# A change to a kernel

A Trainium2 kernel in raw Bass. Each change is traced through the code before it is run; then its result is given, and at the end why.

## The inputs

From the reference program:

~~~python
kernel_name = 'mk_early_fusion_d1_tok_img256_r4_bab89b'
~~~

The reference program's inputs, by name, type and shape:

~~~text
x: float32 [16, 3, 224, 224]
txt: float32 [16, 512, 64]
L0_tok_W_embed: float32 [192, 64]
L0_tok_b_embed: float32 [64]
L0_tok_W_gcn: float32 [3, 64, 64]
L0_tok_b_gcn: float32 [3, 64]
L0_tok_W_out: float32 [64, 64]
L0_tok_b_out: float32 [64]
L0_tok_edge_index: int32 [2, 3024]
L0_attn_kw1: float32 [64, 64]
L0_attn_kb1: float32 [64]
L0_attn_kw2: float32 [32, 64]
L0_attn_kb2: float32 [32]
L0_attn_qw1: float32 [64, 64]
L0_attn_qb1: float32 [64]
L0_attn_qw2: float32 [32, 64]
L0_attn_qb2: float32 [32]
L0_attn_vw: float32 [64, 64]
L0_attn_vb: float32 [64]
L0_ffn_gate_w: float32 [64, 8]
L0_ffn_gate_b: float32 [8]
L0_ffn_w1: float32 [8, 64, 256]
L0_ffn_b1: float32 [8, 256]
L0_ffn_w2: float32 [8, 256, 64]
L0_ffn_b2: float32 [8, 64]
~~~

## The kernel

This version passes the check below. Parts that the changes do not touch are left out, as marked.

~~~python
import concourse.bass as bass
from concourse import mybir
from contextlib import ExitStack
F32 = mybir.dt.float32
F16 = mybir.dt.float16
I32 = mybir.dt.int32
ALU = mybir.AluOpType
ACT = mybir.ActivationFunctionType
AX = mybir.AxisListType
P = 128
BATCH = 16
PAIRS = BATCH // 2
D = 64
GRID = 28
PATCH = 8
CHANNELS = 3
SIDE = GRID * PATCH
NODES = GRID * GRID
# ... lines 19 to 21 left out
LAYERS = 3
PHASES = 32
EXPERTS = 8
# ... lines 25 to 30 left out
NODE_CHUNK, NODE_CHUNKS = 112, NODES // 112
TEXT_CHUNK, TEXT_CHUNKS = 128, TEXT // 128
CHUNKS = NODE_CHUNKS + TEXT_CHUNKS
ROWS = 2 * CHUNKS
GROUPS = [(0, 4, 112, 0), (4, 7, 112, 448), (7, 11, 128, 784)]
# ... lines 36 to 41 left out
ROW = 132
ROW_H, ROW_PRB, ROW_TOK = D, 2 * D, 2 * D + 1
NOWHERE = 1 << 20
TILE = 120
TILES = CAPACITY // TILE
STEP_TILES = 3
STEPS = TILES // STEP_TILES
STEP_COLS = STEP_TILES * TILE
EXPERT_PAIRS = EXPERTS // 2
BLANK_ROWS = 9
SLOTS = 3
# ... lines 53 to 59 stand in the diff
FFN_LOOP_STEPS = 21
_widths = [("ident", P), ("causal", P), ("position", NODES), ("nodes", NODES), ("rnorm", CHUNKS),
           ("expert_less_8", EXPERTS), ("slot_base", EXPERTS), ("carry", EXPERTS * ROWS), ("token", ROWS),
           ("fold", 1), ("sin_scale", 1), ("sin_bias", 1)]
CONST = {}
_at = 0
for _n, _w in _widths:
    CONST[_n] = (_at, _at + _w)
    _at += _w
CONST_COLS = _at
def first_token(chunk):
    return chunk * NODE_CHUNK if chunk < NODE_CHUNKS else NODES + (chunk - NODE_CHUNKS) * TEXT_CHUNK
def tokens_in(chunk):
    return NODE_CHUNK if chunk < NODE_CHUNKS else TEXT_CHUNK
def later(step, k):
    ep, i, u = step
    i, u = i + (u + k) // SLOTS, (u + k) % SLOTS
    if isinstance(i, int) and i >= TURNS:
# ... lines 78 to 87 left out
        self.eng, self.sem, self.base, self.n = eng, sem, 0, 0
    def done(self, ins):
        self.n += 1
        ins.then_inc(self.sem, 1)
# ... lines 92 to 95 left out
def build(nc, d):
    ctx = ExitStack()
    with ctx:
        def sb(name, shape, dt=F32):
            return ctx.enter_context(nc.sbuf_tensor("sb_" + name, shape, dt))
        def sem(name):
            return ctx.enter_context(nc.semaphore(name))
# ... lines 103 to 105 left out
        def cst(name, p=P):
            return const[0:p, CONST[name][0]:CONST[name][1]]
# ... lines 108 to 110 left out
        embed_w = sb("embed_w", [96, 4, P])
        gcn_w = sb("gcn_w", [P, LAYERS, P])
        out_w = sb("out_w", [P, P])
        q1_w, k1_w, v_w = sb("q1_w", [P, P]), sb("k1_w", [P, P]), sb("v_w", [P, P])
        q2_w, k2_w = sb("q2_w", [P, P]), sb("k2_w", [P, P])
        gate_w = sb("gate_w", [P, 2 * EXPERTS])
        bias = sb("bias", [P, 8])
        b1_col = sb("b1_col", [P, EXPERTS, 2])
        out_b, v_b = sb("out_b", [P, 2, D]), sb("v_b", [P, 2, D])
        gate_b = sb("gate_b", [P, 2, EXPERTS])
# ... lines 121 to 123 left out
        adj = sb("adj", [NODE_CHUNK, NODE_CHUNKS, NODES])
        pos_b = sb("pos_b", [P, NODES])
        image = sb("image", [96, GRID, SIDE])
        hT = sb("hT", [P, NODES])
        hw = sb("hw", [NODE_CHUNK, NODE_CHUNKS, P])
# ... lines 129 to 152 left out
        nodes16 = hT[:, 0:NODES // 2].bitcast(F16)
# ... lines 154 to 161 left out
        diag = phk_tok[0:NODE_CHUNK, 0:NODE_CHUNKS, 0:NODE_CHUNK]
        blank = phk[0:TILE, 0:BLANK_ROWS * ROW]
        def flat(t, p, n):
            names = "abc"[0:len(t.shape) - 1]
            v = t[:, :] if len(names) == 1 else t[tuple([slice(None)] * len(t.shape))].rearrange(
# ... lines 167 to 170 left out
                       .rearrange("p (v n r) -> p v n r", v=2, r=ROW - D) for u in range(SLOTS)]
        xT = [t[:, 0:STEP_COLS] for t in (xnT, h1q, h1k)]
        mid = [flat(t, P, 4 * STEP_COLS).rearrange("p (v h n) -> p v h n", v=2, h=2) for t in (phq_pad, v_pad, masked)]
        y_work = [flat(t, TILE, 2 * STEP_TILES * D).rearrange("p (v n d) -> p v n d", v=2, d=D)
                  for t in (tq, tk, phq, phk)]
        y_out = [flat(h0, TILE, CHUNKS * P)[:, 384 * u:384 * u + 384].rearrange("p (v n d) -> p v n d", v=2, d=D)
                 for u in range(SLOTS)]
        y_token = [sb(f"y_token{u}", [TILE, 2 * STEP_TILES], I32) for u in range(SLOTS)]
        TB, HB, YB = 7, [0, 1, 2, 3], [4, 5]
        bank = [ctx.enter_context(nc.psum_tensor(f"bank{i}", [P, 512], F32)) for i in range(8)]
        A, X, S, R = [0, 1], [2, 3, 4], [5, 6], 7
# ... lines 182 to 188 stand in the diff
        text_loaded = sem("text_loaded")
        zeroed = sem("zeroed")
        blank_ready = sem("blank_ready")
        blank_written = sem("blank_written")
        dve_steps = sem("dve_steps")
        hot_ready = sem("hot_ready")
        hot_used = sem("hot_used")
        setup_steps = sem("setup_steps")
        counts_filled, counts_drained = sem("counts_filled"), sem("counts_drained")
        degree_filled = sem("degree_filled")
        diag_ready = sem("diag_ready")
        dinv_filled = sem("dinv_filled")
        far_ready, far_filled, far_known = sem("far_ready"), sem("far_filled"), sem("far_known")
        adj_ready = sem("adj_ready")
# ... lines 203 to 224 left out
        def att_fill(q, use):
            if use == "xn2T":
                if isinstance(q, int) and q == PAIRS - 1:
                    return PAIRS * len(ATT_USES) - 1
                return (q + 1) * len(ATT_USES) + ATT_USES.index(use) - 1
            at = ATT_USES.index(use)
            if at > ATT_USES.index("xn2T") or not (isinstance(q, int) and q == 0):
                at -= 1
            return q * len(ATT_USES) + at
        def att_filled(eng, q, use, g):
            eng.wait_ge(filled[X[g]], att_fill(q, use) + 1)
        def att_free(eng, q, use, g):
            eng.wait_ge(drained[X[g]], att_fill(q, use) + 1)
        def att_drained(eng, q, use, g):
            eng.wait_ge(drained[X[g]], att_fill(q, use) + 2)
        def tok_filled(eng, p, use, h):
            eng.wait_ge(filled[A[h]], p * len(TOK_USES) + TOK_USES.index(use) + 1)
        def tok_free(eng, p, use, h):
            eng.wait_ge(drained[A[h]], p * len(TOK_USES) + TOK_USES.index(use) + 1)
        def score_filled(eng, q, f):
            eng.wait_ge(filled[S[f % 2]], q * 3 + f // 2 + 1)
        def score_free(eng, q, f):
            eng.wait_ge(drained[S[f % 2]], q * 3 + f // 2 + 1)
        def score_drained(eng, q, f):
            eng.wait_ge(drained[S[f % 2]], q * 3 + f // 2 + 2)
        def route_filled(eng, r, use):
            eng.wait_ge(filled[R], r * 2 + use + 1)
        def route_free(eng, r, use):
            eng.wait_ge(drained[R], r * 2 + use + 1)
        def route_drained(eng, r, use):
            eng.wait_ge(drained[R], r * 2 + use + 2)
        def score_view(f, n):
            return bank[S[f % 2]][0:n, :].rearrange("p (k n) -> p k n", n=P)[:, :, 0:n]
        NEAR_WINDOWS = [(max(s - 1, 0) * NODE_CHUNK, min(s + 2, NODE_CHUNKS) * NODE_CHUNK) for s in range(NODE_CHUNKS)]
        HALVES = [(0, 4, 0, 448), (4, 7, 448, 336)]
        @block.sync
        def _(sp):
            sp.dma_start(const[:, :], d["constants"]).then_inc(consts_loaded, 16)
            sp.dma_start(edges_i[:, :, :], d["edge_index"].rearrange("t (p c) -> p t c", p=EDGE_P))\
                .then_inc(edges_loaded, 16)
            def load_image(p):
                for s in range(2):
                    for b in range(2):
                        for c in range(CHANNELS):
                            row = 48 * s + 24 * b + 8 * c
                            src = d["x"][bass.ds(p * 2 + b, 1), c].rearrange("o (g i) w -> i (o g) w", i=PATCH)
                            sp.dma_start(image[row:row + PATCH, :, 0:SIDE - s], src[:, :, s:SIDE])\
                                .then_inc(image_loaded, 16)
            def load_text(p):
                for b in range(2):
                    src = d["txt"][bass.ds(p * 2 + b, 1)].rearrange("o (t p) d -> p (o t) d", p=TEXT_CHUNK)
                    sp.dma_start(h0[:, NODE_CHUNKS:, b, :], src).then_inc(text_loaded, 16)
            def store_h1(q):
                for b in range(2):
                    dst = d["out"][bass.ds(q * 2 + b, 1)]
                    src = rows[:, :, ROW_H:ROW_H + D].rearrange("p (c b) d -> p c b d", b=2)[:, :, b, :]
                    sp.dma_start(dst[:, 0:NODES].rearrange("o (c p) d -> p (o c) d", p=NODE_CHUNK),
                                 src[0:NODE_CHUNK, 0:NODE_CHUNKS]).then_inc(h1_written, 16)
                    sp.dma_start(dst[:, NODES:L].rearrange("o (c p) d -> p (o c) d", p=TEXT_CHUNK),
                                 src[:, NODE_CHUNKS:]).then_inc(h1_written, 16)
            sp.wait_ge(zeroed, 1)
            w = d["W_embed"].rearrange("(c i m s) h -> s c i m h", c=CHANNELS, i=PATCH, s=2)
            for s in range(2):
# ... lines 288 to 315 stand in the diff
            load_image(1)
            sp.wait_ge(zeroed, 3)
            for e in range(EXPERTS):
                at = D * (e % 2)
                sp.dma_start(w1[at:at + D, e // 2, e % 2, :], d["w1"][e]).then_inc(expert_w_loaded, 16)
                sp.dma_start(w2[:, e, :, 0:D], d["w2"][e].rearrange("(h f) d -> f h d", h=2))\
                    .then_inc(expert_w_loaded, 16)
                sp.dma_start(b1_col[:, e, :], d["b1"][e].rearrange("(h f) -> f h", h=2),
                             allow_slow_non_contiguous=True).then_inc(expert_w_loaded, 16)
                sp.dma_start(b2_row[:, e, :], d["b2"][e].partition_broadcast(P)).then_inc(expert_w_loaded, 16)
            def turn(p, r):
                if not (isinstance(p, int) and p == PAIRS - 1):
                    sp.wait_ge(filled[A[1]], p * len(TOK_USES) + 1)
                    load_image(p + 1)
                sp.wait_ge(h0_kept, p)
                load_text(p)
                if r is not None:
                    sp.wait_ge(slots_ready, r + 1)
                    sp.wait_ge(h1_in_rows, r + 1)
                    store_h1(r)
            turn(1, None)
            with sp.Fori(2, PAIRS - 1) as p:
                turn(p, p - 2)
            turn(PAIRS - 1, PAIRS - 3)
            for r in (PAIRS - 2, PAIRS - 1):
                sp.wait_ge(slots_ready, r + 1)
                sp.wait_ge(h1_in_rows, r + 1)
                store_h1(r)
            sp.wait_ge(rows_scattered, PAIRS * ROWS * 16)
# ... lines 345 to 349 left out
            def load_xn(step):
                for v in range(2):
                    sp.dma_start(expert_xn[step[2]][:, :, v, :], expert_tiles(step, v)[:, :, 0:D])\
                        .then_inc(expert_xn_loaded[step[2]], 16)
            def load_rows(step):
                for v in range(2):
                    sp.dma_start(expert_rows[step[2]][:, v, :, :], expert_tiles(step, v)[:, :, D:ROW])\
                        .then_inc(rows_loaded[step[2]], 16)
            def load_ahead(step):
                if later(step, SLOTS):
                    sp.wait_ge(filled[TB], BASE[TB] + number(step) + 1)
                    load_xn(later(step, SLOTS))
                if later(step, 1):
                    sp.wait_ge(y_ready, number(step) - 1)
# ... lines 364 to 367 left out
            for u in range(2):
                sp.wait_ge(filled[TB], BASE[TB] + u + 1)
                load_xn((0, 1, u))
            load_ahead((0, 0, 2))
            for ep in range(EXPERT_PAIRS):
                first = 1 if ep == 0 else 0
                with sp.Fori(first, TURNS - 1) as i:
# ... lines 375 to 379 left out
        def _(pool):
            for t in (embed_w, gcn_w, out_w, q1_w, k1_w, v_w, q2_w, k2_w):
                pool.memset(flat(t, t.shape[0], t.shape[1] * (t.shape[2] if len(t.shape) > 2 else 1)), 0.0)
            pool.memset(gate_w[:, :], 0.0).then_inc(zeroed, 1)
# ... lines 384 to 392 left out
            pool.wait_ge(adj_ready, 1)
            pool.memset(phq_pad[:, :, :].rearrange("p a b -> p (a b)"), 0.0).then_inc(zeroed, 1)
            pool.memset(v_pad[:, :, :, :].rearrange("p a b c -> p (a b c)"), 0.0).then_inc(zeroed, 1)
            def pad_queries(q):
                for g, (c0, c1, n, t0) in enumerate(GROUPS):
                    w = (c1 - c0) * n
                    wait_apart(pool, phq_ready, 3 * q + g + 1, pool_waits)
                    for b in range(2):
                        half = slice(b * D, b * D + D)
                        ins = pool.tensor_scalar(phq_pad[half, b, t0:t0 + w], phq[half, t0:t0 + w], 1.0, 0.0,
                                                 ALU.mult, ALU.add)
# ... lines 404 to 441 left out
        def _(act):
            def copy_tok_hw(p, l):
                for h, (s0, s1, _, _) in enumerate(HALVES):
                    tok_filled(act, p, f"hw{l}", h)
                    act.activation(hw[:, s0:s1, :],
                                   bank[A[h]][0:NODE_CHUNK, 0:(s1 - s0) * P].rearrange("p (s n) -> p s n", n=P),
                                   ACT.Copy).then_inc(drained[A[h]], 1)
            def att_columns(q, use, dst, func, col):
                for g, (c0, c1, n, t0) in enumerate(GROUPS):
                    w = (c1 - c0) * n
                    att_filled(act, q, use, g)
                    b = {} if col is None else {"bias": bias[:, col:col + 1]}
                    act.activation(dst[:, t0:t0 + w], bank[X[g]][:, 0:w], func, **b).then_inc(drained[X[g]], 1)
            def sines(q, src, dst, first, ready):
                for g, (c0, c1, n, t0) in enumerate(GROUPS):
                    w = (c1 - c0) * n
                    act.wait_ge(folded, 6 * q + first + g + 1)
                    act.activation(dst[:, t0:t0 + w], src[:, t0:t0 + w], ACT.Sin, bias=cst("sin_bias"),
                                   scale=cst("sin_scale")).then_inc(ready, 1)
            def step(p, q, r):
                if q is not None:
                    act.activation(junk[0][:, :], cst("sin_bias"), ACT.Silu)
# ... lines 464 to 481 left out
                if q is not None:
                    for g, (c0, c1, n, _) in enumerate(GROUPS):
                        att_filled(act, q, "kT", g)
                        act.activation(phk_tok[0:n, c0:c1, :],
                                       bank[X[g]][0:n, 0:(c1 - c0) * P].rearrange("p (c n) -> p c n", n=P),
                                       ACT.Copy).then_inc(drained[X[g]], 1)
# ... lines 488 to 494 left out
                        act.wait_ge(h1_in_rows, r + 1)
                    act.activation(h1[:, :, :], h0[:, :, :, :].rearrange("p c b d -> p (c b) d"), ACT.Copy)\
                        .then_inc(h0_kept, 1)
                if r is not None:
                    act.wait_ge(xn2_ready, 3 * r + 3)
                    act.activation(rows[:, :, 0:D], xn[:, :, :, :].rearrange("p c b d -> p (c b) d"), ACT.Copy)\
                        .then_inc(norm_in_rows, 1)
            act.wait_ge(blank_ready, 1)
            for e in range(EXPERTS):
                part = slots[e * CAPACITY:(e + 1) * CAPACITY, :].rearrange("(p k m) r -> p k (m r)", p=TILE,
                                                                           m=BLANK_ROWS)
# ... lines 506 to 513 stand in the diff
                step(it, it - 1, it - 2)
            step(None, PAIRS - 1, PAIRS - 2)
            step(None, None, PAIRS - 1)
            def copy_columns(step):
                act.wait_ge(filled[TB], BASE[TB] + number(step) + 1)
                act.activation(xT[step[2]], bank[TB][:, 0:STEP_COLS], ACT.Copy).then_inc(drained[TB], 1)
            def relu_hidden(step):
                for v, h in ((0, 0), (0, 1), (1, 0)):
                    b = HB[2 * v + h]
                    act.wait_ge(filled[b], BASE[b] + number(step) + 1)
                    act.activation(mid[step[2]][:, v, h, :], bank[b][:, 0:STEP_COLS], ACT.Relu,
                                   bias=b1_col[:, 2 * step[0] + v, h:h + 1]).then_inc(drained[b], 1)
# ... lines 526 to 541 left out
        def _(pe):
# ... lines 543 to 545 left out
            def count_edges(i, u, passes, windows, first):
                pe.wait_ge(hot_ready, (i + passes * EDGE_TURNS) * EDGE_UNROLL + u + 1)
                for s, (n0, n1) in enumerate(windows):
                    ins = pe.matmul(bank[s][0:NODE_CHUNK, 0:n1 - n0],
                                    hot_src[0:EDGE_P, u, s * NODE_CHUNK:(s + 1) * NODE_CHUNK],
                                    hot_dst[0:EDGE_P, u, n0:n1], start=first, stop=False)
                ins.then_inc(hot_used, 1)
            def count_all(passes, windows):
                for u in range(EDGE_UNROLL):
                    count_edges(0, u, passes, windows, u == 0)
                with pe.Fori(1, EDGE_TURNS) as i:
                    for u in range(EDGE_UNROLL):
                        count_edges(i, u, passes, windows, False)
                for s, (n0, n1) in enumerate(windows):
                    lo, hi = max(n0, s * NODE_CHUNK), min(n1, (s + 1) * NODE_CHUNK)
                    lo, hi = (lo, hi) if lo < hi else (n0, n0 + 1)
                    eye = (ident16[0:NODE_CHUNK, lo - s * NODE_CHUNK:hi - s * NODE_CHUNK]
                           if s * NODE_CHUNK <= lo < (s + 1) * NODE_CHUNK else zero16[0:NODE_CHUNK, 0:1])
                    ins = pe.matmul(bank[s][0:NODE_CHUNK, lo - n0:hi - n0], ident16[0:NODE_CHUNK, 0:NODE_CHUNK], eye,
                                    start=False, stop=True)
# ... lines 566 to 571 stand in the diff
                                        ones[0:NODE_CHUNK, 0:1], start=(s == sources[0]), stop=(s == sources[-1]))
                ins.then_inc(degree_filled, 1)
                embed_first()
                pe.wait_ge(diag_ready, 1)
                for s in range(NODE_CHUNKS):
                    h = 0 if s < 4 else 1
                    at = (s - HALVES[h][0]) * NODE_CHUNK
                    ins = pe.matmul(bank[2 + h][0:P, at:at + NODE_CHUNK], ones[0:NODE_CHUNK, :], diag[:, s, :],
                                    start=True, stop=True)
                ins.then_inc(dinv_filled, 1)
            def embed(p):
                pe.wait_ge(image_loaded, (p + 1) * 12 * 16)
                for h in range(2):
                    tok_free(pe, p, "embed", h)
                    g0, g1 = ((0, 16), (16, 28))[h]
                    for m in range(4):
                        ins = pe.matmul(bank[A[h]][:, 0:(g1 - g0) * GRID], embed_w[:, m, :],
                                        image[:, g0:g1, 2 * m:SIDE:PATCH], start=(m == 0), stop=(m == 3))
                    ins.then_inc(filled[A[h]], 1)
            def node_products(p, use, w):
                for h, (s0, s1, _, _) in enumerate(HALVES):
                    tok_free(pe, p, use, h)
                    for s in range(s0, s1):
                        ins = pe.matmul(bank[A[h]][0:NODE_CHUNK, (s - s0) * P:(s - s0 + 1) * P],
                                        hT[:, s * NODE_CHUNK:(s + 1) * NODE_CHUNK], w, start=True, stop=True)
                    ins.then_inc(filled[A[h]], 1)
            def aggregate(p, l, h, banded):
# ... lines 599 to 604 stand in the diff
                        near = range(max(d - 1, 0), min(d + 2, NODE_CHUNKS))
                        for s in near:
                            ins = pe.matmul(bank[A[h]][:, (d - d0) * NODE_CHUNK:(d - d0 + 1) * NODE_CHUNK], hw[:, s, :],
                                            adj[:, s, d * NODE_CHUNK:(d + 1) * NODE_CHUNK],
                                            start=(s == near[0]), stop=(s == near[-1]))
                else:
                    for s in range(NODE_CHUNKS):
                        ins = pe.matmul(bank[A[h]][:, 0:w], hw[:, s, :], adj[:, s, n0:n0 + w],
                                        start=(s == 0), stop=(s == NODE_CHUNKS - 1))
                ins.then_inc(filled[A[h]], 1)
            def turn_tokens(q, use, src, ready):
                for g, (c0, c1, n, _) in enumerate(GROUPS):
                    pe.wait_ge(ready, 3 * q + g + 1)
                    att_free(pe, q, use, g)
                    for c in range(c0, c1):
                        ins = pe.transpose(bank[X[g]][:, (c - c0) * n:(c - c0 + 1) * n], src(c, n),
                                           cst("ident")[0:n, 0:n])
                    ins.then_inc(filled[X[g]], 1)
            def project(q, use, w, src):
                for g, (c0, c1, n, t0) in enumerate(GROUPS):
                    cols = (c1 - c0) * n
                    att_free(pe, q, use, g)
                    ins = pe.matmul(bank[X[g]][:, 0:cols], w[:, :], src[:, t0:t0 + cols], start=True, stop=True)
                    ins.then_inc(filled[X[g]], 1)
            def values(q):
                for g, (c0, c1, n, _) in enumerate(GROUPS):
                    att_free(pe, q, "v", g)
                    for c in range(c0, c1):
                        t = first_token(c)
                        ins = pe.matmul(bank[X[g]][0:n, (c - c0) * P:(c - c0 + 1) * P], xnT[:, t:t + n], v_w[:, :],
                                        start=True, stop=True)
                    ins.then_inc(filled[X[g]], 1)
            def key_rows(q):
                for g, (c0, c1, n, _) in enumerate(GROUPS):
                    att_free(pe, q, "kT", g)
                    pe.wait_ge(phk_ready, 3 * q + g + 1)
                    for c in range(c0, c1):
                        t = first_token(c)
                        ins = pe.transpose(bank[X[g]][0:n, (c - c0) * P:(c - c0 + 1) * P], phk[:, t:t + n],
                                           cst("ident"))
                    ins.then_inc(filled[X[g]], 1)
            def key_values(q):
                for g, (c0, c1, n, _) in enumerate(GROUPS):
# ... lines 648 to 652 left out
            def scores(q, f):
# ... lines 654 to 656 left out
                for j, c in enumerate(SCORE_FILLS[f]):
# ... lines 658 to 661 left out
            def retrieve(q, f):
                score_drained(pe, q, f)
                for j, c in enumerate(SCORE_FILLS[f]):
                    t, n = first_token(c), tokens_in(c)
                    g = [i for i, G in enumerate(GROUPS) if G[0] <= c < G[1]][0]
# ... lines 667 to 677 left out
            def gates(q):
                route_free(pe, q, 0)
                for c in range(CHUNKS):
# ... lines 681 to 683 left out
                    ins = pe.matmul(bank[R][0:n, 16 * c:16 * c + 16], xnT[:, t:t + n], gate_w[:, :],
                                    start=True, stop=True)
                ins.then_inc(filled[R], 1)
            def counts(q):
                route_free(pe, q, 1)
                pe.wait_ge(onehot_ready, q + 1)
                nodes, all_cols = NODE_CHUNKS * 2 * EXPERTS, ROWS * EXPERTS
                for k, lhs in enumerate((causal16, ones16)):
# ... lines 692 to 695 left out
            def step(p, q, r, banded):
                if p is not None and not (isinstance(p, int) and p == 0):
                    embed(p)
                if q is not None:
                    turn_tokens(q, "xnT", lambda c, n: xn[0:n, c, :, :].rearrange("p b d -> p (b d)"),
                                xn_ready)
                    project(q, "k1", k1_w, xnT)
                    project(q, "q1", q1_w, xnT)
                if p is not None:
                    node_products(p, "hw0", gcn_w[:, 0, :])
# ... lines 706 to 714 left out
                if p is not None:
                    node_products(p, "hw1", gcn_w[:, 1, :])
# ... lines 717 to 725 left out
                if p is not None:
                    node_products(p, "hw2", gcn_w[:, 2, :])
# ... lines 728 to 733 left out
                    counts(r)
                if p is not None:
                    aggregate(p, 2, 1, banded)
                if q is not None:
                    retrieve(q, 0)
                    scores(q, 2)
                if p is not None:
                    node_products(p, "out", out_w[:, :])
                if q is not None:
                    for f in range(1, 6):
                        retrieve(q, f)
# ... lines 745 to 763 stand in the diff
                for half in range(2):
                    if half:
                        pe.wait_ge(counts_drained, NODE_CHUNKS)
                    count_all(half, [(half * HALF_NODES, (half + 1) * HALF_NODES)] * NODE_CHUNKS)
                pe.wait_ge(counts_drained, 2 * NODE_CHUNKS)
                normalize(False, first_embedding)
                pairs(False)
            step(None, PAIRS - 1, PAIRS - 2, False)
            step(None, None, PAIRS - 1, False)
            pe.wait_ge(expert_w_loaded, EXPERTS * 4 * 16)
            def turn_rows(step):
                n, u = number(step), step[2]
                pe.wait_ge(expert_xn_loaded[u], (step[1] + step[0] * TURNS + 1) * 2 * 16)
                pe.wait_ge(drained[TB], BASE[TB] + n + 1)
                for k in range(STEP_TILES):
                    ins = pe.transpose(bank[TB][:, k * TILE:(k + 1) * TILE],
                                       expert_xn[u][:, k, :, :].rearrange("p v d -> p (v d)"),
                                       cst("ident")[0:TILE, 0:TILE])
                ins.then_inc(filled[TB], 1)
            def up(step):
                n, u = number(step), step[2]
                pe.wait_ge(drained[TB], BASE[TB] + n + 2)
                for v in range(2):
                    for h in range(2):
                        b = HB[2 * v + h]
                        pe.wait_ge(drained[b], BASE[b] + n + 1)
                        pe.matmul(bank[b][:, 0:STEP_COLS], w1[:, step[0], v, h * P:(h + 1) * P], xT[u],
                                  start=True, stop=True).then_inc(filled[b], 1)
            def down(step):
                n, u = number(step), step[2]
                for v in range(2):
                    pe.wait_ge(drained[YB[v]], BASE[YB[v]] + n + 1)
                    for h in range(2):
                        b = HB[2 * v + h]
                        pe.wait_ge(drained[b], BASE[b] + n + 2)
# ... lines 799 to 820 left out
        def _(dve):
            steps = Steps(dve, dve_steps)
            done, settle = steps.done, steps.settle
            def rsqrt(y, v, vh, t):
                done(dve.tensor_scalar(vh, v, -0.5, None, ALU.mult))
                done(dve.tensor_scalar(y.bitcast(I32), v.bitcast(I32), -0.5, RSQRT_SEED, ALU.mult, ALU.add))
                settle()
                for _ in range(3):
# ... lines 829 to 832 left out
                    done(dve.scalar_tensor_tensor(y, t, 1.5, y, ALU.add, ALU.mult))
# ... lines 834 to 841 left out
            for s in range(2, NODE_CHUNKS):
                settle()
                done(dve.scalar_tensor_tensor(edge_block[:, :, :], edges_f[:, :, :], float(s * NODE_CHUNK),
                                              edge_block[:, :, :], ALU.is_ge, ALU.add))
# ... lines 846 to 853 left out
            dve.tensor_reduce(far_sum[:, :], apart, AX.X, ALU.add).then_inc(far_ready, 1)
            dve.wait_ge(consts_loaded, 16)
            done(dve.tensor_copy(nodes16, cst("nodes")))
            done(dve.tensor_copy(ident16[:, :], cst("ident")))
# ... lines 858 to 862 left out
                dve.tensor_scalar(hot_src[0:EDGE_P, u, :], nodes16[0:EDGE_P, :],
                                  edges_f[:, 0, bass.ds(i * EDGE_UNROLL + u, 1)], None, ALU.is_equal)
                dve.tensor_scalar(hot_dst[0:EDGE_P, u, :], nodes16[0:EDGE_P, :],
                                  edges_f[:, 1, bass.ds(i * EDGE_UNROLL + u, 1)], None, ALU.is_equal)\
                    .then_inc(hot_ready, 1)
            def more_one_hots(passes):
                with dve.Fori(1, EDGE_TURNS) as i:
                    for u in range(EDGE_UNROLL):
                        dve.wait_ge(hot_used, (i - 1 + passes * EDGE_TURNS) * EDGE_UNROLL + u + 1)
                        one_hot(i, u)
            def take_counts(passes, windows):
# ... lines 874 to 881 stand in the diff
                rsqrt(dinv, deg, vh, t)
                for s in range(NODE_CHUNKS):
# ... lines 884 to 889 stand in the diff
                        lo, hi = max(n0, h0_), min(n1, h0_ + w)
                        if lo < hi:
                            ins = dve.scalar_tensor_tensor(adj[:, s, lo:hi], adj[:, s, lo:hi], dinv[:, s:s + 1],
                                                           bank[2 + h][0:NODE_CHUNK, lo - h0_:hi - h0_],
                                                           ALU.mult, ALU.mult)
                ins.then_inc(adj_ready, 1)
            for u in range(EDGE_UNROLL):
                one_hot(0, u)
            dve.wait_ge(far_known, 1)
            with dve.If(dve.value_load(far_edges[0:1, 0:1]) == 0):
                more_one_hots(0)
                take_counts(0, NEAR_WINDOWS)
                dve.wait_ge(counts_drained, NODE_CHUNKS)
                for h in range(2):
                    dve.sem_inc(drained[A[h]], 1)
                scale_counts(NEAR_WINDOWS)
            with dve.Else():
                for half in range(2):
                    if half:
                        for u in range(EDGE_UNROLL):
                            dve.wait_ge(hot_used, (EDGE_TURNS - 1) * EDGE_UNROLL + u + 1)
                            one_hot(0, u)
                    more_one_hots(half)
                    take_counts(half, [(half * HALF_NODES, (half + 1) * HALF_NODES)] * NODE_CHUNKS)
                dve.wait_ge(counts_drained, 2 * NODE_CHUNKS)
                for h in range(2):
                    dve.sem_inc(drained[A[h]], 1)
# ... lines 917 to 924 stand in the diff
            done(dve.memset(route[:, :, :].rearrange("p a b -> p (a b)"), 0.0))
            dve.wait_ge(adj_ready, 1)
            for b in range(8):
                if b not in A:
                    dve.sem_inc(drained[b], 1)
            settle()
            dve.wait_ge(zeroed, 2)
            def row_stats(src, r0, r1):
                for r in range(r0, r1):
                    done(dve.bn_stats(stats[:, r, :], src[:, r, :]))
            def layer_norm(src, dst, ready, between=None):
# ... lines 936 to 938 left out
                done(dve.tensor_tensor(mean, me, mo, ALU.add))
                done(dve.tensor_tensor(dm, me, mo, ALU.subtract))
                done(dve.tensor_tensor(var, se, so, ALU.add))
# ... lines 942 to 944 left out
                done(dve.tensor_scalar(var, var, 1.0 / D, LN_EPS, ALU.mult, ALU.add))
                settle()
                wide = mean.unsqueeze(2).to_broadcast([P, ROWS, D])
                done(dve.tensor_tensor(dst, src, wide, ALU.subtract))
                done(dve.scalar_tensor_tensor(var, dm, 0.25, var, ALU.mult, ALU.add))
                settle()
                if between:
                    between()
                rsqrt(y, var, vh, t)
                for c0, c1, _, _ in GROUPS:
                    part = slice(2 * c0, 2 * c1)
                    dve.tensor_tensor(dst[:, part, :], dst[:, part, :],
                                      y[:, part].unsqueeze(2).to_broadcast([P, 2 * (c1 - c0), D]), ALU.mult)\
# ... lines 958 to 968 stand in the diff
                    dve.tensor_scalar(hT[:, n0:n0 + w], bank[A[h]][:, 0:w], bias[:, l + 1:l + 2], 0.0,
                                      ALU.add, ALU.max).then_inc(drained[A[h]], 1)
            def store_nodes(p):
                if not (isinstance(p, int) and p == 0):
                    dve.wait_ge(h0_kept, p)
                for h, (s0, s1, _, _) in enumerate(HALVES):
                    tok_filled(dve, p, "out", h)
                    dve.tensor_tensor(h0[0:NODE_CHUNK, s0:s1, :, :],
                                      bank[A[h]][0:NODE_CHUNK, 0:(s1 - s0) * P]
                                      .rearrange("p (s b d) -> p s b d", b=2, d=D),
                                      out_b[0:NODE_CHUNK].unsqueeze(1).to_broadcast([NODE_CHUNK, s1 - s0, 2, D]),
                                      ALU.add).then_inc(drained[A[h]], 1)
            def text_stats(p):
                dve.wait_ge(text_loaded, (p + 1) * 2 * 16)
                row_stats(h0_rows, 2 * NODE_CHUNKS, ROWS)
            def node_stats(p, h):
                dve.wait_ge(drained[A[h]], (p + 1) * len(TOK_USES) + 1)
                row_stats(h0_rows, 2 * HALVES[h][0], 2 * HALVES[h][1])
            def store_values(q):
                for g, (c0, c1, n, _) in enumerate(GROUPS):
                    att_filled(dve, q, "v", g)
                    dve.tensor_tensor(v_pad[0:n, c0:c1, 0:4:3, :],
                                      bank[X[g]][0:n, 0:(c1 - c0) * P].rearrange("p (c b d) -> p c b d", b=2, d=D),
                                      v_b[0:n].unsqueeze(1).to_broadcast([n, c1 - c0, 2, D]),
                                      ALU.add).then_inc(drained[X[g]], 1)
            def fold(q, use, t):
                for g, (c0, c1, n, t0) in enumerate(GROUPS):
                    w = (c1 - c0) * n
                    att_drained(dve, q, use, g)
                    dve.scalar_tensor_tensor(t[:, t0:t0 + w], t[:, t0:t0 + w], cst("fold"), t[:, t0:t0 + w],
                                             ALU.mult, ALU.max).then_inc(folded, 1)
            def add_states(q):
                for g, (c0, c1, _, _) in enumerate(GROUPS):
                    att_filled(dve, q, "kv", g)
                    for c in range(c0, c1):
                        at = (c - c0) * P
                        if c < CHUNKS - 1:
                            for b in range(2):
                                half = slice(b * D, b * D + D)
                                new, part = state[half, c + 1, half], bank[X[g]][half, at + b * D:at + b * D + D]
                                if c == 0:
                                    done(dve.tensor_copy(new, part))
                                else:
                                    done(dve.tensor_tensor(new, part, state[half, c, half], ALU.add))
                            settle()
                    dve.tensor_copy(junk[1][:, :], bank[X[g]][:, 0:1]).then_inc(drained[X[g]], 1)
            def mask_scores(q, f):
                score_filled(dve, q, f)
                n, k = tokens_in(SCORE_FILLS[f][0]), 2 * len(SCORE_FILLS[f])
                dve.tensor_tensor(masked[0:n, f % 3, 0:k, 0:n], score_view(f, n)[:, 0:k, :],
                                  cst("causal", n)[:, 0:n].unsqueeze(1).to_broadcast([n, k, n]), ALU.mult)\
                    .then_inc(drained[S[f % 2]], 1)
            def add_retrieved(q, g):
                c0, c1, n, _ = GROUPS[g]
                att_filled(dve, q, "out", g)
                dve.wait_ge(h0_kept, q + 1)
                for c in range(c0, c1):
                    ins = dve.scalar_tensor_tensor(
                        h1[0:n, 2 * c:2 * c + 2, :],
                        bank[X[g]][0:n, (c - c0) * P:(c - c0 + 1) * P].rearrange("p (b d) -> p b d", b=2),
                        cst("rnorm", n)[:, c:c + 1], h1[0:n, 2 * c:2 * c + 2, :], ALU.mult, ALU.add)
                ins.then_inc(drained[X[g]], 1)
# ... lines 1031 to 1036 left out
            def wide(x):
                return x.unsqueeze(2).to_broadcast([P, ROWS, EXPERTS])
            def wide_e(x):
                return x.unsqueeze(1).to_broadcast([P, ROWS, EXPERTS])
            def shift_logits(q):
                route_filled(dve, q, 0)
                for n, c0, c1 in ((NODE_CHUNK, 0, NODE_CHUNKS), (TEXT_CHUNK, NODE_CHUNKS, CHUNKS)):
                    ins = dve.tensor_tensor(route[0:n, 2, 16 * c0:16 * c1].rearrange("p (c k) -> p c k", k=16),
                                            bank[R][0:n, 16 * c0:16 * c1].rearrange("p (c k) -> p c k", k=16),
                                            gate_b[0:n].rearrange("p b e -> p (b e)").unsqueeze(1)
                                            .to_broadcast([n, c1 - c0, 16]), ALU.add)
                    if c0:
                        ins.then_inc(drained[R], 1)
# ... lines 1050 to 1056 left out
            def choose(q):
                dve.wait_ge(exp_ready, q + 1)
                total, inv, prb, idx = (small[:, k, :] for k in (7, 8, 9, 10))
                done(dve.tensor_reduce(total, by_expert(1), AX.X, ALU.add))
# ... lines 1061 to 1071 left out
                done(dve.tensor_tensor(by_expert(3), by_expert(3), wide_e(cst("expert_less_8")), ALU.mult))
# ... lines 1073 to 1075 left out
                done(dve.tensor_tensor(by_expert(4), wide_e(cst("expert_less_8")), wide(idx), ALU.is_equal))
                settle()
                dve.tensor_copy(onehot16[:, :], route[:, 4, :]).then_inc(onehot_ready, 1)
            def place(q):
# ... lines 1080 to 1085 left out
                done(dve.tensor_tensor_scan(route[:, 6, :], cst("carry"), route[:, 5, :], 0.0, ALU.mult, ALU.add))
# ... lines 1087 to 1090 left out
                done(dve.tensor_tensor(b3, b3, base[:, :].unsqueeze(2).to_broadcast([P, EXPERTS, ROWS]), ALU.add))
                settle()
                done(dve.tensor_tensor(base[:, :], base[:, :],
                                       route[:, 6, :].rearrange("p (e r) -> p e r", e=EXPERTS)[:, :, ROWS - 1], ALU.add))
                dve.tensor_tensor(route[:, 7, :].rearrange("p (c b e) -> p c b e", b=2, e=EXPERTS)[:, :, 0, :],
                                  bank[R][:, 0:n].rearrange("p (c b e) -> p c b e", b=2, e=EXPERTS)[:, :, 0, :],
                                  route[:, 5, :].rearrange("p (e b c) -> p c b e", e=EXPERTS, b=2)[:, :, 0, :], ALU.add)
                dve.tensor_tensor(route[:, 7, :].rearrange("p (c b e) -> p c b e", b=2, e=EXPERTS)[:, :, 1, :],
                                  bank[R][:, 0:n].rearrange("p (c b e) -> p c b e", b=2, e=EXPERTS)[:, :, 1, :],
                                  route[:, 5, :].rearrange("p (e b c) -> p c b e", e=EXPERTS, b=2)[:, :, 1, :], ALU.add)\
                    .then_inc(drained[R], 1)
                route_drained(dve, q, 1)
                done(dve.tensor_scalar(route[:, 6, :], route[:, 7, :], float(CAPACITY), float(NOWHERE), ALU.is_gt, ALU.mult))
                done(dve.tensor_tensor(by_expert(7), by_expert(7), wide_e(cst("slot_base")), ALU.add))
                settle()
                done(dve.tensor_tensor(route[:, 7, :], route[:, 7, :], route[:, 6, :], ALU.add))
                settle()
                done(dve.tensor_tensor(route[:, 7, :], route[:, 7, :], route[:, 4, :], ALU.mult))
                settle()
                done(dve.tensor_reduce(small[:, 11, :], by_expert(7), AX.X, ALU.add))
                done(dve.tensor_copy(rows[:, :, ROW_TOK].bitcast(I32), cst("token")))
                settle()
                done(dve.tensor_scalar(cst("token"), cst("token"), float(2 * L), None, ALU.add))
# ... lines 1114 to 1120 stand in the diff
                if q is not None:
                    store_values(q)
                if r is not None:
                    if q is not None:
                        att_filled(dve, q, "xnT", 2)
                    else:
                        dve.wait_ge(norm_in_rows, r)
                    layer_norm(h1[:, :, :], xn_rows, xn2_ready, q is not None and (lambda: fold(q, "k2", tk)))
                elif q is not None:
                    fold(q, "k2", tk)
                if p is not None:
# ... lines 1132 to 1183 left out
            def relu_hidden(step):
                b = HB[3]
                dve.wait_ge(filled[b], BASE[b] + number(step) + 1)
                dve.tensor_scalar(mid[step[2]][:, 1, 1, :], bank[b][:, 0:STEP_COLS],
                                  b1_col[:, 2 * step[0] + 1, 1:2], 0.0, ALU.add, ALU.max).then_inc(drained[b], 1)
            def expert_step(step):
# ... lines 1190 to 1195 left out
                for v in range(2):
                    e = 2 * ep + v
                    dve.wait_ge(filled[YB[v]], BASE[YB[v]] + n + 1)
                    dve.tensor_tensor(y[:, v], bank[YB[v]][0:TILE, 0:STEP_TILES * P]
                                      .rearrange("p (k n) -> p k n", n=P)[:, :, 0:D],
                                      b2_row[0:TILE, e, :].unsqueeze(1).to_broadcast([TILE, STEP_TILES, D]),
                                      ALU.add).then_inc(drained[YB[v]], 1)
                for v in range(2):
                    dve.wait_ge(drained[YB[v]], BASE[YB[v]] + n + 2)
# ... lines 1205 to 1213 left out
                done(dve.tensor_tensor(lf, lf, hf, ALU.add))
# ... lines 1215 to 1217 left out
                if not (isinstance(m, int) and m == 0):
# ... lines 1219 to 1221 left out
                dve.tensor_tensor(y_out[u].rearrange("p v k d -> p (v k) d"), lf, er[:, :, 0:D], ALU.add)\
# ... lines 1223 to 1241 left out
def constants():
# ... lines 1243 to 1253 left out
    put("position", np.concatenate([pe.T, pe.T]))
    put("nodes", np.arange(NODES)[None])
    first = np.array([first_token(k) for k in range(CHUNKS)])
    put("rnorm", 1 / np.sqrt((first[None] + p[:, None] + 1.0) * PHASES))
# ... lines 1258 to 1261 left out
    cosine = (p % D < PHASES)
# ... lines 1263 to 1266 left out
def kernel(**inputs):
# ... lines 1268 to 1271 left out
    for n in ("W_embed", "b_embed", "W_gcn", "b_gcn", "W_out", "b_out"):
        short["L0_tok_" + n] = n
    for n in ("kb1", "kb2", "qb1", "qb2", "vb"):
        short["L0_attn_" + n] = n
    for n in ("gate_w", "gate_b", "w1", "b1", "w2", "b2"):
# ... lines 1277 to 1288 left out
~~~

## The check

Each version is built for the chip and then run in the instruction-level simulator with its race detector on. The run must end, and the outputs must be finite and agree with the reference within bounds. A version can fail by a data race, a semaphore race, a deadlock, NaN or inf, wrong values, a read of memory that it has not written, or a refusal by the build. The simulator fills memory that was never written with NaN and refuses most reads of bytes that still belong to an earlier tile.

## Change 1, to the kernel above

~~~diff
--- before.py
+++ after.py
@@ -53,7 +53,9 @@
 TURNS = STEPS // SLOTS
 TOK_USES = ["embed", "hw0", "agg0", "hw1", "agg1", "hw2", "agg2", "out"]
 ATT_USES = ["xnT", "k1", "q1", "v", "k2", "q2", "xn2T", "kT", "kv", "out"]
-WEIGHT_LOADS = 12 + 2 * (LAYERS + 4 + 4 + 1 + 6 + 4 + 3)
+EMBED_LOADS = 6
+TOK_LOADS = 2 * 5
+ATT_LOADS = 2 * (3 + 4 + 1 + 2 + 4 + 2)
 ZEROED = 7
 BASE = {0: 8 * PAIRS, 1: 8 * PAIRS, 2: 10 * PAIRS, 3: 10 * PAIRS, 4: 10 * PAIRS, 5: 3 * PAIRS, 7: 2 * PAIRS}
 LOOP_STEPS = 125
@@ -182,7 +184,7 @@
         filled = [sem(f"filled_bank{i}") for i in range(8)]
         drained = [sem(f"drained_bank{i}") for i in range(8)]
         consts_loaded = sem("consts_loaded")
-        weights_loaded = sem("weights_loaded")
+        embed_w_loaded, tok_w_loaded, att_w_loaded = sem("embed_w_loaded"), sem("tok_w_loaded"), sem("att_w_loaded")
         expert_w_loaded = sem("expert_w_loaded")
         edges_loaded = sem("edges_loaded")
         image_loaded = sem("image_loaded")
@@ -288,28 +290,32 @@
                 for b in range(2):
                     for c in range(CHANNELS):
                         row = 48 * s + 24 * b + 8 * c
-                        sp.dma_start(embed_w[row:row + PATCH, :, b * D:b * D + D], w[s, c]).then_inc(weights_loaded, 16)
+                        sp.dma_start(embed_w[row:row + PATCH, :, b * D:b * D + D], w[s, c]).then_inc(embed_w_loaded, 16)
             load_image(0)
-            for b in range(2):
-                half = slice(b * D, b * D + D)
-                cols = [d["b_embed"]] + [d["b_gcn"][l] for l in range(LAYERS)] + [d["qb1"], d["kb1"]]
-                for i, v in enumerate(cols):
-                    sp.dma_start(bias[half, i:i + 1], v.unsqueeze(1)).then_inc(weights_loaded, 16)
-                for l in range(LAYERS):
-                    sp.dma_start(gcn_w[half, l, half], d["W_gcn"][l]).then_inc(weights_loaded, 16)
-                for tile, name in ((out_w, "W_out"), (q1_w, "qw1T"), (k1_w, "kw1T"), (v_w, "vwT")):
-                    sp.dma_start(tile[half, half], d[name]).then_inc(weights_loaded, 16)
+            halves = [slice(b * D, b * D + D) for b in range(2)]
+            for b, half in enumerate(halves):
+                sp.dma_start(bias[half, 0:1], d["b_embed"].unsqueeze(1)).then_inc(tok_w_loaded, 16)
+                sp.dma_start(gcn_w[half, :, half], d["W_gcn"].rearrange("l i o -> i l o")).then_inc(tok_w_loaded, 16)
+                sp.dma_start(bias[half, 1:1 + LAYERS], d["b_gcn"].rearrange("l f -> f l"),
+                             allow_slow_non_contiguous=True).then_inc(tok_w_loaded, 16)
+                sp.dma_start(out_w[half, half], d["W_out"]).then_inc(tok_w_loaded, 16)
+                sp.dma_start(out_b[:, b, :], d["b_out"].partition_broadcast(P)).then_inc(tok_w_loaded, 16)
+            for b, half in enumerate(halves):
+                for tile, name in ((q1_w, "qw1T"), (k1_w, "kw1T"), (v_w, "vwT")):
+                    sp.dma_start(tile[half, half], d[name]).then_inc(att_w_loaded, 16)
                 for tile, name in ((q2_w, "qw2T"), (k2_w, "kw2T")):
                     for r in range(2):
                         at = b * D + r * PHASES
-                        sp.dma_start(tile[half, at:at + PHASES], d[name]).then_inc(weights_loaded, 16)
-                sp.dma_start(gate_w[half, b * EXPERTS:(b + 1) * EXPERTS], d["gate_w"]).then_inc(weights_loaded, 16)
+                        sp.dma_start(tile[half, at:at + PHASES], d[name]).then_inc(att_w_loaded, 16)
+                sp.dma_start(gate_w[half, b * EXPERTS:(b + 1) * EXPERTS], d["gate_w"]).then_inc(att_w_loaded, 16)
+                for i, name in ((4, "qb1"), (5, "kb1")):
+                    sp.dma_start(bias[half, i:i + 1], d[name].unsqueeze(1)).then_inc(att_w_loaded, 16)
                 for i, name in ((6, "qb2"), (7, "kb2")):
                     for r in range(2):
                         at = b * D + r * PHASES
-                        sp.dma_start(bias[at:at + PHASES, i:i + 1], d[name].unsqueeze(1)).then_inc(weights_loaded, 16)
-                for tile, name in ((out_b, "b_out"), (v_b, "vb"), (gate_b, "gate_b")):
-                    sp.dma_start(tile[:, b, :], d[name].partition_broadcast(P)).then_inc(weights_loaded, 16)
+                        sp.dma_start(bias[at:at + PHASES, i:i + 1], d[name].unsqueeze(1)).then_inc(att_w_loaded, 16)
+                for tile, name in ((v_b, "vb"), (gate_b, "gate_b")):
+                    sp.dma_start(tile[:, b, :], d[name].partition_broadcast(P)).then_inc(att_w_loaded, 16)
             sp.wait_ge(zeroed, 2)
             load_text(0)
             sp.wait_ge(filled[A[1]], 1)
@@ -506,8 +512,8 @@
                 act.dma_start(part, blank.unsqueeze(1).to_broadcast([TILE, TILES // BLANK_ROWS, BLANK_ROWS * ROW]))\
                     .then_inc(blank_written, 16)
             act.wait_ge(consts_loaded, 16)
-            act.wait_ge(weights_loaded, WEIGHT_LOADS * 16)
             step(0, None, None)
+            act.wait_ge(att_w_loaded, ATT_LOADS * 16)
             act.wait_ge(blank_written, 16 * EXPERTS)
             step(1, 0, None)
             with act.Fori(2, PAIRS) as it:
@@ -566,6 +572,8 @@
                 ins.then_inc(counts_filled, 1)
             def normalize(near, embed_first):
                 for t in range(NODE_CHUNKS):
+                    if near:
+                        pe.wait_ge(counts_drained, min(t + 2, NODE_CHUNKS))
                     sources = [s for s in range(NODE_CHUNKS) if abs(s - t) <= 1 or not near]
                     for s in sources:
                         ins = pe.matmul(bank[7][0:NODE_CHUNK, t:t + 1], adj[:, s, t * NODE_CHUNK:(t + 1) * NODE_CHUNK],
@@ -599,6 +607,8 @@
                 if h == 0:
                     for k in range(2):
                         tok_free(pe, p, f"agg{l}", k)
+                    if isinstance(p, int) and p == 0:
+                        pe.wait_ge(adj_ready, 1)
                 d0, d1, n0, w = HALVES[h]
                 if banded:
                     for d in range(d0, d1):
@@ -745,19 +755,19 @@
                         if f + 2 < 6:
                             scores(q, f + 2)
             def pairs(banded):
-                pe.wait_ge(adj_ready, 1)
+                pe.wait_ge(tok_w_loaded, TOK_LOADS * 16)
                 step(0, None, None, banded)
+                pe.wait_ge(att_w_loaded, ATT_LOADS * 16)
                 pe.wait_ge(zeroed, ZEROED)
                 step(1, 0, None, banded)
                 with pe.Fori(2, PAIRS) as it:
                     step(it, it - 1, it - 2, banded)
             def first_embedding():
-                pe.wait_ge(weights_loaded, WEIGHT_LOADS * 16)
+                pe.wait_ge(embed_w_loaded, EMBED_LOADS * 16)
                 embed(0)
             pe.wait_ge(far_known, 1)
             with pe.If(pe.value_load(far_edges[0:1, 0:1]) == 0):
                 count_all(0, NEAR_WINDOWS)
-                pe.wait_ge(counts_drained, NODE_CHUNKS)
                 normalize(True, first_embedding)
                 pairs(True)
             with pe.Else():
@@ -874,8 +884,15 @@
                 dve.wait_ge(counts_filled, passes + 1)
                 for s, (n0, n1) in enumerate(windows):
                     dve.tensor_copy(adj[:, s, n0:n1], bank[s][0:NODE_CHUNK, 0:n1 - n0]).then_inc(counts_drained, 1)
+            def store_embedding(p):
+                for h, (_, _, n0, w) in enumerate(HALVES):
+                    tok_filled(dve, p, "embed", h)
+                    dve.tensor_tensor(hT[:, n0:n0 + w], bank[A[h]][:, 0:w], pos_b[:, n0:n0 + w], ALU.add)\
+                        .then_inc(drained[A[h]], 1)
             def scale_counts(windows):
                 deg, dinv, vh, t = (small[0:NODE_CHUNK, k, 0:NODE_CHUNKS] for k in range(4))
+                dve.wait_ge(tok_w_loaded, TOK_LOADS * 16)
+                done(dve.tensor_scalar(pos_b[:, :], cst("position"), bias[:, 0:1], None, ALU.add))
                 dve.wait_ge(degree_filled, 1)
                 done(dve.tensor_copy(deg, bank[7][0:NODE_CHUNK, 0:NODE_CHUNKS]))
                 settle()
@@ -884,6 +901,7 @@
                     ins = dve.tensor_scalar(diag[:, s, :], cst("ident", NODE_CHUNK)[:, 0:NODE_CHUNK], dinv[:, s:s + 1],
                                             None, ALU.mult)
                 ins.then_inc(diag_ready, 1)
+                store_embedding(0)
                 dve.wait_ge(dinv_filled, 1)
                 for s, (n0, n1) in enumerate(windows):
                     for h, (_, _, h0_, w) in enumerate(HALVES):
@@ -917,8 +935,6 @@
                 scale_counts([(0, NODES)] * NODE_CHUNKS)
             steps = Steps(dve, dve_steps)
             done, settle = steps.done, steps.settle
-            dve.wait_ge(weights_loaded, WEIGHT_LOADS * 16)
-            done(dve.tensor_scalar(pos_b[:, :], cst("position"), bias[:, 0:1], None, ALU.add))
             done(dve.tensor_copy(causal16[:, :], cst("causal")))
             done(dve.memset(ones16[:, :], 1.0))
             done(dve.memset(base[:, :], 0.0))
@@ -958,11 +974,6 @@
                         .then_inc(ready, 1)
             h0_rows = h0[:, :, :, :].rearrange("p c b d -> p (c b) d")
             xn_rows = xn[:, :, :, :].rearrange("p c b d -> p (c b) d")
-            def store_embedding(p):
-                for h, (_, _, n0, w) in enumerate(HALVES):
-                    tok_filled(dve, p, "embed", h)
-                    dve.tensor_tensor(hT[:, n0:n0 + w], bank[A[h]][:, 0:w], pos_b[:, n0:n0 + w], ALU.add)\
-                        .then_inc(drained[A[h]], 1)
             def relu_nodes(p, l):
                 for h, (_, _, n0, w) in enumerate(HALVES):
                     tok_filled(dve, p, f"agg{l}", h)
@@ -1114,7 +1125,7 @@
                 dve.tensor_copy(slot_idx[:, :], small[:, 11, :]).then_inc(slots_ready, 1)
                 settle()
             def step(p, q, r):
-                if p is not None:
+                if p is not None and not (isinstance(p, int) and p == 0):
                     store_embedding(p)
                 if r is not None:
                     h1_stats(r)
~~~

### Trace

1. Hunks in order.
 - Constants: `WEIGHT_LOADS` becomes `EMBED_LOADS = 6`, `TOK_LOADS = 2 * 5` and `ATT_LOADS = 2 * (3 + 4 + 1 + 2 + 4 + 2)`.
 - Semaphores: `weights_loaded` becomes three.
 - SP queue: embed weights on `embed_w_loaded`; bias 0:4, `gcn_w`, `out_w`, `out_b` on `tok_w_loaded`; the rest on `att_w_loaded`. `W_gcn` and `b_gcn` become one DMA per half.
 - ACT: the weight wait moves after `step(0, None, None)` and covers only the attention weights.
 - PE `normalize`: per-column waits on `counts_drained`, touching `adj` and bank 7.
 - PE `aggregate`: an `adj_ready` wait for pair 0.
 - PE `pairs`, `first_embedding` and the near branch: waits are replaced or removed.
 - DVE: `store_embedding` moves up, and its pair 0 call goes into `scale_counts` together with `pos_b`. The later `pos_b` block and weight wait go, and `step` skips pair 0.

2. Token loads. Each half issues `b_embed`, `W_gcn`, `b_gcn`, `W_out` and `b_out`, which is 5. Two halves give 10, and the wait is 160. All ten are needed, so the count agrees. Destination `gcn_w[half, :, half]` has 64 partitions, 3 layers and 64 columns, matching `l i o -> i l o`. `bias[half, 1:1 + LAYERS]` is 64 by 3, matching `l f -> f l`, and it carries `allow_slow_non_contiguous=True`. Both put the partitions in dim 0.

3. Attention loads. Each half has 3 tiles, 2*2 for `q2_w`/`k2_w`, 1 gate, 2 for `qb1`/`kb1`, 2*2 for `qb2`/`kb2`, and 2 broadcasts: 16. Two halves give 32, equal to `ATT_LOADS`. Old columns 4 and 5 were `qb1` and `kb1`, and they still are.

4. Embed loads. The issuing lines are `for s in range(2):`, `for b in range(2):`, `for c in range(CHANNELS):` and `sp.dma_start(embed_w[row:row + PATCH, :, b * D:b * D + D], w[s, c]).then_inc(embed_w_loaded, 16)`. By hand:
 - s=0, b=0: rows 0, 8, 16.
 - s=0, b=1: rows 24, 32, 40.
 - s=1, b=0: rows 48, 56, 64.
 - s=1, b=1: rows 72, 80, 88.

 That is 12 DMAs, ending at 192. The old constant agrees: its leading term was 12, and its second was 2*25, where 25 = 6 + 3 + 4 + 4 + 1 + 4 + 3. The new wait is `pe.wait_ge(embed_w_loaded, EMBED_LOADS * 16)`, that is 96. Is 96 enough by some other path?

5. `embed(0)` reads `embed_w[:, m, :]`, all 96 rows, for m = 0..3. At 96 only half of the total has arrived. The Trainium skill (DMA: Bandwidth & Descriptors) states that completion is not FIFO per issuing engine and that an intermediate value does not tell which bytes have landed. Each `[8, 4, 64]` transfer can post part of its 16 at once while its data is outstanding. Value 96 can therefore be met by any six DMAs, or by a mix of partial increments from all twelve. Rows 48 to 95 have no guarantee, and neither do rows 0 to 47.

6. Does another wait cover those twelve? `pe.wait_ge(image_loaded, (p + 1) * 12 * 16)` counts image DMAs, issued later on the same queue. `zeroed` comes from Pool memsets and precedes the loads. `hot_ready`, `far_known` and `counts_drained` hang on edges and constants, not on `embed_w`. `tok_free` for pair 0 follows `dve.sem_inc(drained[A[h]], 1)`, after the counts. None of the printed new waits on `embed_w_loaded` is at 192. The old line waited for the whole total. The suspicion stands: this wait can be met by different sets of increments.

7. Per-column degree waits. For t=0 the wait is 2, and sources are s=0,1. For t=3 the wait is 5, and sources are 2,3,4. For t=5 and t=6 the wait is 7, and the highest source is 6. `take_counts` increments after each `s` in order, so `min(t + 2, NODE_CHUNKS)` covers source t+1. PE writes bank 7 while DVE drains banks 0 to 6: no shared bank. The last columns need all 7 drains, so later writes to banks 0 to 3 are free. In the far branch `near` is false, and the retained wait `pe.wait_ge(counts_drained, 2 * NODE_CHUNKS)` covers all columns.

8. Does the early embedding deadlock? PE order: degree matmuls, `degree_filled`, `embed(0)`, wait `diag_ready`. DVE order: `degree_filled`, diag, `diag_ready`, then `store_embedding(0)`, then `dinv_filled`. `embed(0)` needs `drained[A[h]]` at 1, and DVE gives that before `scale_counts`. `store_embedding(0)` needs `filled` at 1, which `embed(0)` gives without waiting on the diag. No cycle appears. `dinv` uses banks 2 and 3 while DVE reads 0 and 1.

9. `hT` aliases `nodes16`. DVE's one-hot reads precede, through `hot_ready`, the counting matmuls, then `counts_filled`, then this write; the alias is ordered. `pos_b` is written with `done` before `settle()`, so it is complete before `store_embedding(0)`. `bias[:, 0:1]` is guarded by `tok_w_loaded`, and the constants by DVE's `consts_loaded` wait. The internals of `Steps.settle` are left out.

10. Moved `adj_ready`. `hw0` uses banks 0 and 1, while DVE scales from banks 2 and 3. `hw0` waits `drained` at 2, given by `store_embedding(0)`. The first `adj` read by PE is in `aggregate(0, 0, 0)`, behind the new wait, and the later ones follow in PE order. Banks 2 to 6 keep DVE's sem_inc after its own `adj_ready` wait.

11. Removed DVE and ACT weight waits. `v_b` is read after `att_filled`, and `gate_b` after `route_filled`; both follow PE's `att_w_loaded` wait. `out_b` and bias 1 to 3 follow DVE's token wait. ACT's q biases follow its own `att_w_loaded` wait; in its `step(0, None, None)` the printed work is `copy_tok_hw`, which uses no bias.

12. Weighing: the splits for tokens and attention close, and the moved embedding closes on the lines printed. The embed count does not: 96 against 192, on every schedule. One reading follows from it. The wait itself is ambiguous among twelve unordered increments. The wait stands before the read on PE, so a semaphore race is forecast first. Wrong values are less likely to show, since the counting pass gives the loads time to land.

Verdict before the run: it fails with a semaphore race (chance of passing: 4 in 100).

### Result

The version failed with a semaphore race.

~~~text
SemaphoreRace: PE (I-1845) waits for semaphore $117 embed_w_loaded >= 96, which can be met by SP (I-55) (incremented it to 16), SP (I-56) (incremented it to 32), SP (I-57) (incremented it to 48), SP (I-58) (incremented it to 64), SP (I-59) (incremented it to 80), SP (I-60) (incremented it to 96) and also by SP (I-61) (incremented it to 112), SP (I-62) (incremented it to 128), SP (I-63) (incremented it to 144), SP (I-64) (incremented it to 160), SP (I-65) (incremented it to 176), SP (I-66) (incremented it to 192): on hardware the wait may pass after either.
~~~

## Trying a fix

Steps 4 to 6 of the trace found this fault: PE (I-1845) waits for `embed_w_loaded >= 96`, while the twelve loads, SP (I-55) to SP (I-66), raise the semaphore to 192. A repair has to make `EMBED_LOADS` twelve, so the wait needs them all.

~~~diff
--- before.py
+++ after.py
@@ -54,5 +54,5 @@
 TOK_USES = ["embed", "hw0", "agg0", "hw1", "agg1", "hw2", "agg2", "out"]
 ATT_USES = ["xnT", "k1", "q1", "v", "k2", "q2", "xn2T", "kT", "kv", "out"]
-EMBED_LOADS = 6
+EMBED_LOADS = 12
 TOK_LOADS = 2 * 5
 ATT_LOADS = 2 * (3 + 4 + 1 + 2 + 4 + 2)
~~~

With `EMBED_LOADS = 12` the wait is for 192, which only the full increments of all twelve DMAs give, so `embed(0)` reads landed weights. The token total of 160 and the attention total of 512 match their loads. The remaining risk is a fault hidden behind the first: the early `store_embedding(0)`, the `hT` alias, the per-column waits on `counts_drained`, or left-out lines that lean on a removed wait. The printed orderings appear to hold, so a pass is likely. Chance of passing: 88 in 100.

The patched version passed the check.

The pass confirms that the count was the fault and that no further fault shows in the check. The patch cures it: 192 is the full total, and the split, the early embedding and the later waits all stay, so nothing is given up. No run tested those hunks alone. The run follows the branch that its edges select, so it does not prove the other. The patched version was not run on a chip.

## Why change 1 failed

For a wait for at least a count of DMA increments, an increment left uncounted is safe only when it is ordered after the wait or after the increments counted. Here it is ordered after neither. The Trainium skill (DMA: Bandwidth & Descriptors) gives the hardware side: completion is not FIFO per issuing engine.

Before the change the same loads counted towards the whole `WEIGHT_LOADS` total, which PE awaited before `embed(0)`.

On a chip too, a count of 96 does not show that any given row of `embed_w` has landed. `embed(0)` also waits for the image loads, issued later on the same queue; whether that wait would in practice cover the weights there was not run.

The trace in hindsight. Steps 4 and 5 decided it and hold. The old total, 12 + 2 * 25 = 62, agrees as well. One sentence of step 10 is false: PE first reads `adj` in the degree matmuls of `normalize`, as step 7 says, and `aggregate(0, 0, 0)` is only its first read of the scaled `adj`; the conclusion of step 10 stands, since the scaling on DVE comes after `degree_filled`. The pass of the patched version, which alters only this constant, answers for the check, on the branch it ran, the doubts of steps 7 to 11: the per-column waits, the early embedding, the `hT` alias, the moved `adj_ready` and the removed weight waits. Step 9 rested partly on the left-out `Steps.settle`, and step 11 on the left-out parts of ACT's `step`: no call of `copy_tok_hw` is printed there, and the printed copy of `h0` into `h1`, whose guard is left out, uses no bias either.

To carry over. When one load semaphore is split into several, recount the DMAs issued on each new semaphore from its loops, and check that each wait that needs all of them equals that full total times 16. A smaller count is safe against the increments it leaves out where they are ordered after the wait or after the increments it counts.
